# A change to a kernel

A Trainium2 kernel in Tile for eight cores. Each change is traced through the code before it is run; then its result is given, and at the end why.

## The inputs

From the reference program:

~~~python
kernel_name = 'mk_flamingo_gated_d1_seqx_r4_5f0d0f'
~~~

The reference program's inputs, by name, type and shape, before any split over the cores:

~~~text
x: bfloat16 [32, 112, 256]
ctx_1024: bfloat16 [32, 375, 256]
fside_Bx16_0: bfloat16 [32, 16]
g_xattn: bfloat16 [1]
g_ffn: bfloat16 [1]
L0_xattn_ln1_w: bfloat16 [256]
L0_xattn_ln1_b: bfloat16 [256]
L0_xattn_ln2_w: bfloat16 [256]
L0_xattn_ln2_b: bfloat16 [256]
L0_xattn_Wq: bfloat16 [256, 1024]
L0_xattn_Wkv: bfloat16 [256, 2048]
L0_xattn_Wout: bfloat16 [1024, 256]
L0_ffn_w1: bfloat16 [1024, 256]
L0_ffn_b1: bfloat16 [1024]
L0_ffn_w2: bfloat16 [256, 1024]
L0_ffn_b2: bfloat16 [256]
~~~

## The kernel

This version passes the check below.

~~~python
import concourse.bass as bass
import concourse.tile as tile
from concourse import mybir
from concourse.masks import make_identity
CORES = ("core_a", "core_b", "hbm")
BF = mybir.dt.bfloat16
F16 = mybir.dt.float16
F32 = mybir.dt.float32
AF = mybir.ActivationFunctionType
OP = mybir.AluOpType
AX = mybir.AxisListType
NB = 4
S = 112
L = 375
D = 256
H = 16
DH = 64
F = 1024
EPS = 1e-5
MAGIC = 1536.0
GPAD = 8 * S + 16
NWARM = 15
def input_shard_spec():
    return {
        "x": (CORES, None, None),
        "ctx_1024": (CORES, None, None),
        "fside_Bx16_0": (CORES, None),
        "L0_ffn_w1": (CORES, None),
        "L0_ffn_w2": (None, CORES),
    }
def kernel(tc: tile.TileContext, ins: dict, outs: list) -> None:
    nc = tc.nc
    x, ctx, fs = ins["x"], ins["ctx_1024"], ins["fside_Bx16_0"]
    Wq, Wkv, Wout = ins["L0_xattn_Wq"], ins["L0_xattn_Wkv"], ins["L0_xattn_Wout"]
    w1, w2 = ins["L0_ffn_w1"], ins["L0_ffn_w2"]
    out = outs[0]
    V, A, G, PE = nc.vector, nc.scalar, nc.gpsimd, nc.tensor
    with (
        tc.tile_pool(name="cst", bufs=1) as cst,
        tc.tile_pool(name="wk", bufs=2) as wk,
        tc.tile_pool(name="sm", bufs=4) as sm,
        tc.tile_pool(name="pq", bufs=2, space=bass.MemoryType.PSUM) as pq,
        tc.tile_pool(name="pg", bufs=4, space=bass.MemoryType.PSUM) as pg,
    ):
        cx = cst.tile([128, 12, D], BF, name="cx")
        cflat = ctx[:, :, :].rearrange("b l d -> (b l) d")
        xs = cst.tile([S, NB, D], BF, name="xs")
        wkv = cst.tile([128, 2, 2 * H * DH], BF, name="wkv")
        wq = cst.tile([128, 2, H * DH], BF, name="wq")
        w1l = cst.tile([128, D], BF, name="w1l")
        w2l = cst.tile([128, 2, 128], BF, name="w2l")
        wo = cst.tile([128, 8, D], BF, name="wo")
        prm = cst.tile([4, 128], BF, name="prm")
        prm2 = cst.tile([4, 128], BF, name="prm2")
        fsb = cst.tile([128, NB, H], BF, name="fsb")
        gts = cst.tile([128, 2], BF, name="gts")
        b1z = cst.tile([128, F], BF, name="b1z")
        G.memset(b1z[:], 0.0)
        b2b = cst.tile([128, D], BF, name="b2b")
        def load_ctx(g):
            hi = min(3, (1500 - g * 384) // 128)
            nc.sync.dma_start(
                out=cx[:, 3 * g:3 * g + hi, :],
                in_=cflat[g * 384:g * 384 + hi * 128, :].rearrange("(t p) d -> p t d", p=128),
            )
        def load_prm(i):
            nm = ["L0_xattn_ln1_w", "L0_xattn_ln1_b", "L0_xattn_ln2_w", "L0_xattn_ln2_b"][i]
            nc.sync.dma_start(out=(prm, prm2)[i // 2][2 * (i % 2):2 * (i % 2) + 2, :], in_=ins[nm][:].rearrange("(k p) -> k p", p=128))
        load_ctx(0)
        nc.scalar.dma_start(out=wkv[:, :, 0:1024], in_=Wkv[:, 0:1024].rearrange("(k p) n -> p k n", p=128))
        nc.sync.dma_start(out=xs[:], in_=x[:, :, :].rearrange("b s d -> s b d"))
        nc.scalar.dma_start(out=wq[:], in_=Wq[:, :].rearrange("(k p) n -> p k n", p=128))
        for i in range(4):
            load_prm(i)
        nc.sync.dma_start(out=fsb[:].rearrange("p b h -> p (b h)"), in_=fs[:, :].rearrange("b h -> (b h)").partition_broadcast(128))
        nc.scalar.dma_start(out=wkv[:, :, 1024:2048], in_=Wkv[:, 1024:2048].rearrange("(k p) n -> p k n", p=128))
        load_ctx(1)
        nc.sync.dma_start(out=gts[:, 0:1], in_=ins["g_xattn"][:].partition_broadcast(128))
        nc.sync.dma_start(out=gts[:, 1:2], in_=ins["g_ffn"][:].partition_broadcast(128))
        load_ctx(2)
        load_ctx(3)
        nc.sync.dma_start(out=cx[0:92, 11, :], in_=cflat[1408:1500, :])
        nc.sync.dma_start(out=wo[:], in_=Wout[:, :].rearrange("(k p) n -> p k n", p=128))
        nc.sync.dma_start(out=w1l[:], in_=w1[:, :])
        nc.sync.dma_start(out=w2l[:], in_=w2[:, :].rearrange("(k p) n -> p k n", p=128))
        nc.sync.dma_start(out=b1z[0:2, :], in_=ins["L0_ffn_b1"][:].partition_broadcast(2))
        nc.sync.dma_start(out=b2b[:], in_=ins["L0_ffn_b2"][:].partition_broadcast(128))
        pre = cst.tile([128, 1], F32, name="pre")
        V.memset(pre[:], 0.0)
        A.activation(pre[:], pre[:], AF.Exp)
        idb = cst.tile([128, 128], BF, name="idb")
        warm = cst.tile([128, 512], BF, name="warm")
        V.memset(warm[:], 0.0)
        wps2 = pq.tile([128, 2, 512], F32, name="wps", tag="qk")
        wps = wps2[:, 0, :]
        for i in range(NWARM):
            PE.matmul(wps, warm[:, 0:128], warm[:], start=True, stop=True)
        make_identity(nc, idb[:])
        mgc = cst.tile([128, 1], F32, name="mgc")
        V.memset(mgc[:], MAGIC)
        idh = cst.tile([128, 128], F16, name="idh")
        G.tensor_copy(idh[:], idb[:])
        ones = cst.tile([128, 128], F32, name="ones")
        V.memset(ones[:], 1.0)
        mhalf = cst.tile([128, 8], F32, name="mhalf")
        V.memset(mhalf[:], -0.5)
        pT = [[cst.tile([128, 3, GPAD], BF, name=f"pT{i}{g}") for g in range(2)] for i in range(NB)]
        vt = [cst.tile([128, 3, H, DH + 1], BF, name=f"vt{b}") for b in range(NB)]
        tg = cst.tile([128, 2], F32, name="tg")
        znT = cst.tile([128, 2, 1536], BF, name="znT")
        V.memset(znT[:, :, 1500:1536], 0.0)
        def rpow(dst, src, n):
            G.tensor_tensor(out=dst, in0=src, in1=mhalf[0:src.shape[0], 0:n], op=OP.pow)
        mvc = cst.tile([128, 12, 2], F32, name="mvc")
        rc = cst.tile([128, 12], F32, name="rc")
        zc = cx
        def ctx_stats(g):
            for t in range(3 * g, 3 * g + 3):
                n = 92 if t == 11 else 128
                st = sm.tile([128, 6], F32, name="stc")
                V.bn_stats(st[0:n, :], cx[0:n, t, :])
                V.bn_aggr(mvc[0:n, t, :], st[0:n, :])
            parts = [(3 * g, 3, 128)] if g < 3 else [(9, 2, 128), (11, 1, 92)]
            for (t0, nt, n) in parts:
                vv = sm.tile([128, 3], F32, name="vv")
                if g == 0:
                    V.tensor_scalar(vv[0:n, 0:nt], mvc[0:n, t0:t0 + nt, 1], EPS, None, op0=OP.add)
                else:
                    G.tensor_scalar(vv[0:n, 0:nt], mvc[0:n, t0:t0 + nt, 1], 1.0, EPS, op0=OP.mult, op1=OP.add)
                rpow(rc[0:n, t0:t0 + nt], vv[0:n, 0:nt], nt)
            yield
            for (t0, nt, n) in parts:
                if g:
                    nm = sm.tile([128, 3], F32, name="nm")
                    G.tensor_scalar(nm[0:n, 0:nt], mvc[0:n, t0:t0 + nt, 0], -1.0, 0.0, op0=OP.mult, op1=OP.add)
                    G.tensor_tensor(out=nm[0:n, 0:nt], in0=nm[0:n, 0:nt], in1=rc[0:n, t0:t0 + nt], op=OP.mult)
                for t in range(t0, t0 + nt):
                    if g == 0:
                        V.tensor_scalar(zc[0:n, t, :], cx[0:n, t, :], mvc[0:n, t, 0:1], rc[0:n, t:t + 1], op0=OP.subtract, op1=OP.mult)
                    else:
                        G.tensor_scalar(zc[0:n, t, :], cx[0:n, t, :], rc[0:n, t:t + 1], nm[0:n, t - t0:t - t0 + 1], op0=OP.mult, op1=OP.add)
        def ctx_T(g):
            for k in range(2):
                tp = pg.tile([128, 384], BF, name="tp", tag="g")
                w = 0
                for j in range(3):
                    t = 3 * g + j
                    n = 92 if t == 11 else 128
                    PE.transpose(tp[:, w:w + n], zc[0:n, t, k * 128:(k + 1) * 128], idb[0:n, 0:n])
                    w += n
                if g == 0 and k == 1:
                    A.activation(znT[:, k, 0:w], tp[:, 0:w], AF.Identity, scale=prc[:, k:k + 1], bias=prc[:, 2 + k:3 + k])
                else:
                    V.tensor_scalar(znT[:, k, g * 384:g * 384 + w], tp[:, 0:w], prc[:, k:k + 1], prc[:, 2 + k:3 + k], op0=OP.mult, op1=OP.add)
                yield
        prc = cst.tile([128, 8], F32, name="prc")
        def params(i):
            pp = wps2[:, 1, 8 * i:8 * i + 2].bitcast(BF)
            PE.transpose(pp, (prm, prm2)[i][:], idb[0:4, 0:4])
            V.tensor_copy(prc[:, 4 * i:4 * i + 4], pp)
        mvx = cst.tile([S, NB, 2], F32, name="mvx")
        zx = cst.tile([S, NB, D], BF, name="zx")
        zxT = cst.tile([128, 2, NB * S], BF, name="zxT")
        def xln():
            st6 = sm.tile([S, NB, 6], F32, name="st6")
            for b in range(2):
                V.bn_stats(st6[:, b, :], xs[:, b, :])
            yield
            for b in range(2, NB):
                V.bn_stats(st6[:, b, :], xs[:, b, :])
            for b in range(NB):
                V.bn_aggr(mvx[:, b, :], st6[:, b, :])
            ve = sm.tile([S, NB], F32, name="ve")
            V.tensor_scalar(ve[:], mvx[:, :, 1], 1.0 + EPS, EPS * EPS, op0=OP.mult, op1=OP.add)
            r2 = sm.tile([S, NB], F32, name="r2")
            rpow(r2[:], ve[:], NB)
            yield
            for b in range(NB):
                V.tensor_scalar(zx[:, b, :], xs[:, b, :], mvx[:, b, 0:1], r2[:, b:b + 1], op0=OP.subtract, op1=OP.mult)
                if b % 2:
                    yield
        qsh = cst.tile([128, 8, NB], F32, name="qsh")
        qsc = cst.tile([128, 8, NB], F32, name="qsc")
        def qparams():
            for half in range(2):
                sl = slice(half * 64, half * 64 + 64)
                V.tensor_copy(qsh[sl, :, :], fsb[sl, :, half::2].rearrange("p b t -> p t b"))
            V.tensor_scalar(qsc[:], qsh[:], 1.0, None, op0=OP.add)
        qT = cst.tile([128, 8, NB * S], BF, name="qT")
        qf = [cst.tile([128, 8, S], F32, name=f"qf{i}") for i in range(1)]
        def xT():
            for k in range(2):
                tp = pg.tile([128, NB * S], BF, name="tp", tag="g")
                for b in range(NB):
                    PE.transpose(tp[:, b * S:(b + 1) * S], zx[:, b, k * 128:(k + 1) * 128], idb[0:S, 0:S])
                V.tensor_scalar(zxT[:, k, :], tp[:], prc[:, 4 + k:5 + k], prc[:, 6 + k:7 + k], op0=OP.mult, op1=OP.add)
                yield
        def qproj(b):
            bank = [pg.tile([128, 512], F32, name="psq", tag="g")[:] for _ in range(2)]
            for m in range(8):
                for k in range(2):
                    PE.matmul(bank[m // 4][:, (m % 4) * S:(m % 4 + 1) * S], wq[:, k, m * 128:(m + 1) * 128],
                              zxT[:, k, b * S:(b + 1) * S], start=(k == 0), stop=(k == 1))
            if b == 0:
                for m in range(8):
                    qo, pi = qT[:, m, b * S:(b + 1) * S], bank[m // 4][:, (m % 4) * S:(m % 4 + 1) * S]
                    if m >= 4:
                        V.tensor_scalar(qo, pi, qsc[:, m, b:b + 1], qsh[:, m, b:b + 1], op0=OP.mult, op1=OP.add)
                    else:
                        A.activation(qo, pi, AF.Identity, scale=qsc[:, m, b:b + 1], bias=qsh[:, m, b:b + 1])
            else:
                f = qf[0]
                for a in range(2):
                    V.tensor_tensor(out=f[:, 4 * a:4 * a + 4, :], in0=bank[a][:, 0:4 * S].rearrange("p (m q) -> p m q", q=S),
                                    in1=qsc[:, 4 * a:4 * a + 4, b:b + 1].to_broadcast([128, 4, S]), op=OP.mult)
                G.tensor_tensor(out=qT[:, :, b * S:(b + 1) * S], in0=f[:], in1=qsh[:, :, b:b + 1].to_broadcast([128, 8, S]), op=OP.add)
            yield
        kT = [cst.tile([128, 8, 378], BF, name=f"kT{b}") for b in range(3)]
        kT.append(kT[0])
        def kproj(b):
            for m in range(8):
                ps = pg.tile([128, 378], F32, name="psk", tag="g")
                for k in range(2):
                    PE.matmul(ps[:], wkv[:, k, m * 128:(m + 1) * 128], znT[:, k, b * L:b * L + 378], start=(k == 0), stop=(k == 1))
                if m % 4 if b else m % 2:
                    V.tensor_copy(kT[b][:, m, :], ps[:])
                else:
                    A.copy(kT[b][:, m, :], ps[:])
                yield
        def vproj(b):
            for t in range(3):
                for n in range(2):
                    ps = pg.tile([128, 512], F32, name="psv", tag="g")
                    for k in range(2):
                        PE.matmul(ps[:], znT[:, k, b * L + 125 * t:b * L + 125 * t + 128],
                                  wkv[:, k, 1024 + n * 512:1024 + (n + 1) * 512], start=(k == 0), stop=(k == 1))
                    src = ps[:].rearrange("p (h d) -> p h d", d=DH)
                    if t == 2 or b > 0 and n:
                        A.copy(vt[b][:, t, 8 * n:8 * n + 8, 0:DH], src)
                    else:
                        V.tensor_copy(vt[b][:, t, 8 * n:8 * n + 8, 0:DH], src)
                    yield
        x1 = cst.tile([S, NB, D], F32, name="x1")
        last_exp = []
        def qk_exp(b):
            P = pT[b]
            for g in range(2):
                for t in range(3):
                    qk = pq.tile([128, 2, 512], F32, name="qk", tag="qk")
                    for j in range(4):
                        m = 4 * g + j
                        for par in range(2):
                            sl = slice(par * 64, par * 64 + 64)
                            PE.matmul(qk[:, par, j * S:(j + 1) * S], kT[b][sl, m, 125 * t:125 * t + 128],
                                      qT[sl, m, b * S:(b + 1) * S], start=True, stop=True)
                    e = A.activation(
                        P[g][0:125, t, 0:8 * S].rearrange("p (j r q) -> p r j q", r=2, q=S),
                        qk[0:125, :, 0:4 * S].rearrange("p r (j q) -> p r j q", q=S),
                        AF.Exp, scale=0.125)
                    last_exp[:] = [e]
                    yield
        rsall = cst.tile([S, NB, H], F32, name="rsall")
        def av_out(b):
            P = pT[b]
            at = wk.tile([S, H, DH], BF, name="at")
            for g in range(2):
                av = pq.tile([128, 2, 512], F32, name="av", tag="qk")
                for i in range(8):
                    for t in range(3):
                        PE.matmul(av[:, i // 4, (i % 4) * 65:(i % 4) * 65 + 65], P[g][0:125, t, i * S:i * S + 128],
                                  vt[b][0:125, t, 8 * g + i, :], start=(t == 0), stop=(t == 2))
                    if i == 3:
                        yield
                a4 = av[0:S, :, 0:260].rearrange("p a (h d) -> p a h d", d=DH + 1)
                rs = rsall[:, b, 8 * g:8 * g + 8].rearrange("p (a h u) -> p a h u", a=2, u=1)
                V.reciprocal(rs, a4[:, :, :, DH:DH + 1])
                V.tensor_tensor(out=at[:, 8 * g:8 * g + 8, :].rearrange("p (a h) d -> p a h d", a=2), in0=a4[:, :, :, 0:DH],
                                in1=rs.to_broadcast([S, 2, 4, DH]), op=OP.mult)
                yield
            tp = pg.tile([128, 8 * S], BF, name="tpa", tag="g")
            for m in range(8):
                PE.transpose(tp[:, m * S:(m + 1) * S], at[:, 2 * m:2 * m + 2, :].rearrange("p h d -> p (h d)"), idb[0:S, 0:S])
            aT = wk.tile([128, 8 * S], BF, name="aT")
            V.tensor_copy(aT[:], tp[:])
            yield
            po = pg.tile([S, D], F32, name="po", tag="g")
            for m in range(8):
                PE.matmul(po[:], aT[:, m * S:(m + 1) * S], wo[:, m, :], start=(m == 0), stop=(m == 7))
            V.scalar_tensor_tensor(out=x1[:, b, :], in0=po[:], scalar=tg[0:S, 0:1], in1=xs[:, b, :], op0=OP.mult, op1=OP.add)
            yield
        wall = cst.tile([128, 8, 512], BF, name="wall")
        wsall = cst.tile([128, 8, 2], F32, name="wsall")
        ws = cst.tile([128, 2], F32, name="ws")
        wloc = cst.tile([128, 512], BF, name="wloc")
        wdq = cst.tile([128, 2], F32, name="wdq")
        wsc = cst.tile([128, 2], F32, name="wsc")
        wcf = cst.tile([128, 3], F32, name="wcf")
        junk = cst.tile([128, F], BF, name="junk")
        def wabs():
            A.activation(junk[:, 0:D], w1l[:], AF.Abs, accum_out=ws[:, 0:1])
            A.activation(junk[:, 0:D], w2l[:].rearrange("p k f -> p (k f)"), AF.Abs, accum_out=ws[:, 1:2])
            gather(wsall[:], ws[:], 4)
            yield
        def wquant():
            red = sm.tile([128, 2], F32, name="red")
            V.tensor_reduce(red[:], wsall[:].rearrange("p r i -> p i r"), axis=AX.X, op=OP.add)
            pt = pg.tile([128, 2], F32, name="pt", tag="g")
            PE.matmul(pt[:], ones[:], red[:], start=True, stop=True)
            V.tensor_scalar(wdq[:], pt[:], 1.0 / (D * F), 1e-5, op0=OP.mult, op1=OP.max)
            V.reciprocal(wsc[:], wdq[:])
            wh = cst.tile([128, 512], F16, name="wh")
            V.tensor_scalar(wh[:, 0:D], w1l[:], wsc[:, 0:1], MAGIC, op0=OP.mult, op1=OP.add)
            V.tensor_scalar(wh[:, D:2 * D], w2l[:].rearrange("p k f -> p (k f)"), wsc[:, 1:2], MAGIC, op0=OP.mult, op1=OP.add)
            V.tensor_scalar(wh[:], wh[:], MAGIC - 1.0, MAGIC + 1.0, op0=OP.max, op1=OP.min)
            yield
            tp = pg.tile([128, 512], F16, name="tpw", tag="g")
            for k in range(4):
                PE.transpose(tp[:, k * 128:(k + 1) * 128], wh[:, k * 128:(k + 1) * 128], idh[:])
            V.tensor_scalar(wloc[:], tp[:], MAGIC, None, op0=OP.subtract)
            gather(wall[:], wloc[:], 5)
            V.tensor_scalar(wcf[:, 0:1], wsc[:, 0:1], 127.0, None, op0=OP.mult)
            V.tensor_scalar(wcf[:, 1:2], wdq[:, 0:1], 1.0 / 127.0, None, op0=OP.mult)
            V.tensor_scalar(wcf[:, 2:3], wdq[:, 1:2], 1.0 / 127.0, tg[:, 1:2], op0=OP.mult, op1=OP.mult)
            yield
        oloc = [cst.tile([S, D], BF, name=f"oloc{b}") for b in range(NB)]
        tb2 = cst.tile([128, D], F32, name="tb2")
        icT = [cst.tile([128, S], BF, name=f"icT{i}") for i in range(2)]
        for i in range(2):
            G.memset(icT[i][:], 0.0)
        def ffn(b):
            st = sm.tile([S, 6], F32, name="fst")
            mv = sm.tile([S, 2], F32, name="fmv")
            V.bn_stats(st[:], x1[:, b, :])
            V.bn_aggr(mv[:], st[:])
            c = sm.tile([S, 8], F32, name="fc")
            G.tensor_scalar(c[:, 0:1], mv[:, 1:2], 1.0 + EPS, EPS * EPS, op0=OP.mult, op1=OP.add)
            rpow(c[:, 3:4], c[:, 0:1], 1)
            xc = wk.tile([S, D], F32, name="xc")
            V.tensor_scalar(xc[:], x1[:, b, :], mv[:, 0:1], None, op0=OP.subtract)
            V.tensor_reduce(c[:, 4:5], xc[:], axis=AX.X, op=OP.max, apply_absolute_value=True)
            yield
            V.tensor_scalar(c[:, 4:5], c[:, 4:5], c[:, 3:4], 1e-5, op0=OP.mult, op1=OP.max)
            V.reciprocal(c[:, 5:6], c[:, 4:5])
            V.tensor_scalar(c[:, 6:7], c[:, 5:6], 127.0, c[:, 3:4], op0=OP.mult, op1=OP.mult)
            icb = sm.tile([S, 2], BF, name="icb")
            G.tensor_tensor(out=c[:, 2:3], in0=c[:, 5:6], in1=wcf[0:S, 0:1], op=OP.mult)
            G.tensor_tensor(out=icb[:, 0:1], in0=c[:, 5:6], in1=wcf[0:S, 0:1], op=OP.mult)
            G.tensor_tensor(out=icb[:, 1:2], in0=c[:, 2:3], in1=icb[:, 0:1], op=OP.subtract)
            G.tensor_tensor(out=c[:, 7:8], in0=c[:, 4:5], in1=wcf[0:S, 1:2], op=OP.mult)
            xqh = wk.tile([S, D], F16, name="xqh")
            V.tensor_scalar(xqh[:], xc[:], c[:, 6:7], MAGIC, op0=OP.mult, op1=OP.add)
            yield
            tp = pg.tile([128, 3 * S], F16, name="tpx", tag="g")
            for k in range(2):
                PE.transpose(tp[:, k * S:(k + 1) * S], xqh[:, k * 128:(k + 1) * 128], idh[0:S, 0:S])
            tpb = tp[0:2, 2 * S:3 * S].bitcast(BF)
            PE.transpose(tpb, icb[:], idb[0:S, 0:S])
            xqT = wk.tile([128, 2 * S], BF, name="xqT")
            V.tensor_scalar(xqT[:], tp[:, 0:2 * S], MAGIC + 127.0, MAGIC, op0=OP.min, op1=OP.subtract)
            A.copy(icT[b % 2][0:2, :], tpb)
            yield
            h = wk.tile([S, F], F32, name="h")
            d = sm.tile([S, 8], F32, name="fd")
            ps = pq.tile([S, F], F32, name="ps1", tag="qk")
            for n in range(2):
                po = ps[:, n * 512:(n + 1) * 512]
                for k in range(2):
                    PE.matmul(po, xqT[:, k * S:(k + 1) * S], wall[:, 4 * n:4 * n + 4, k * 128:(k + 1) * 128], start=(k == 0), stop=False)
                PE.matmul(po, icT[b % 2][:], b1z[:, n * 512:(n + 1) * 512], start=False, stop=True)
            ge = A.activation(h[:], ps[:], AF.Gelu, scale=c[:, 7:8])
            tc.add_manual_dep(ge.ins, last_exp[0].ins.name,
                              mybir.DependencyInfo(mybir.DependencyClass.NoSync, mybir.DependencyReason.DATA), reason="one table switch")
            A.activation(junk[0:S, :], h[:], AF.Square, accum_out=d[:, 0:1])
            V.tensor_reduce(d[:, 1:2], h[:], axis=AX.X, op=OP.max, apply_absolute_value=True)
            yield
            G.tensor_scalar(d[:, 0:1], d[:, 0:1], 1.0 / F, EPS, op0=OP.mult, op1=OP.add)
            rpow(d[:, 2:3], d[:, 0:1], 1)
            yield
            V.tensor_scalar(d[:, 3:4], d[:, 1:2], d[:, 2:3], 1e-5, op0=OP.mult, op1=OP.max)
            V.reciprocal(d[:, 4:5], d[:, 3:4])
            V.tensor_scalar(d[:, 5:6], d[:, 4:5], 127.0, d[:, 2:3], op0=OP.mult, op1=OP.mult)
            hqh = wk.tile([S, F], F16, name="hqh")
            if b == NB - 1:
                V.tensor_scalar(hqh[:], h[:], d[:, 5:6], MAGIC, op0=OP.mult, op1=OP.add)
            else:
                A.activation(hqh[:], h[:], AF.Identity, scale=d[:, 5:6], bias=mgc[0:S, :])
            G.tensor_tensor(out=d[:, 6:7], in0=d[:, 3:4], in1=wcf[0:S, 2:3], op=OP.mult)
            xb = wk.tile([S, D], F32, name="xb")
            G.tensor_tensor(out=xb[:], in0=x1[:, b, :], in1=tb2[0:S, :], op=OP.add)
            yield
            tp = pg.tile([128, 8 * S], F16, name="tph", tag="g")
            for m in range(8):
                PE.transpose(tp[:, m * S:(m + 1) * S], hqh[:, m * 128:(m + 1) * 128], idh[0:S, 0:S])
            hqT = wk.tile([128, 8 * S], BF, name="hqT")
            V.tensor_scalar(hqT[:], tp[:], MAGIC + 127.0, MAGIC, op0=OP.min, op1=OP.subtract)
            yield
            po = pg.tile([S, D], F32, name="po2", tag="g")
            for m in range(8):
                PE.matmul(po[:], hqT[:, m * S:(m + 1) * S], wall[:, m, 256:512], start=(m == 0), stop=(m == 7))
            V.scalar_tensor_tensor(out=oloc[b][:], in0=po[:], scalar=d[:, 6:7], in1=xb[:], op0=OP.mult, op1=OP.add)
            yield
        def chain(*gens):
            for g in gens:
                yield from g
        def merge(main, fill, n):
            acc = 0.0
            for _ in main:
                acc += n
                while acc >= 1.0:
                    acc -= 1.0
                    next(fill, None)
            for _ in fill:
                pass
        def run(*gens):
            for g in gens:
                for _ in g:
                    pass
        every = cst.tile([S, NB, 8, D], BF, name="every")
        with tc.collective(replica_groups=[list(range(8))], shared_outs=[every[:], wall[:], wsall[:]], sems=NB + 2) as cc:
            def gather(dst, src, k):
                inc = cc.remote_dma_broadcast_einops(dst, src, remote_sem=cc.sems[k], repeat="R p f -> S p R f")
                cc.wait_inc(cc.sems[k], inc, acquire=[dst])
            def send(b):
                gather(every[:, b], oloc[b][:], b)
                nc.sync.dma_start(out=out[:, :, :].rearrange("(r b) s d -> b s r d", b=NB)[b], in_=every[:, b])
            ET = mybir.EngineType
            with tc.manual_schedule(engines={ET.PE, ET.Activation, ET.DVE}):
                c0 = ctx_stats(0)
                next(c0)
                xg = xln()
                next(xg)
                run(c0)
                next(xg)
                c0t = ctx_T(0)
                params(0)
                next(c0t)
                run(c0t)
                for i in range(4):
                    PE.matmul(wps, warm[:, 0:128], warm[:], start=True, stop=True)
                params(1)
                run(xg)
                kg = kproj(0)
                next(kg), next(kg), next(kg), next(kg)
                xt = xT()
                next(xt)
                run(xt)
                qparams()
                run(kg)
                run(qproj(0))
                c1 = ctx_stats(1)
                next(c1)
                run(c1)
                for b in range(NB):
                    G.memset(vt[b][:, :, :, DH:DH + 1], 1.0)
                for i in range(NB):
                    for g in range(2):
                        G.memset(pT[i][g][:, :, 8 * S:GPAD], 0.0)
                q0 = qk_exp(0)
                next(q0), next(q0)
                A.activation(tg[:], gts[:], AF.Tanh)
                run(wabs())
            merge(q0, chain(vproj(0), qproj(1), ctx_T(1), ctx_stats(2), kproj(1), ctx_T(2)), 20 / 4)
            merge(qk_exp(1), chain(kproj(2), qproj(2), ctx_stats(3), ctx_T(3)), 13 / 6)
            merge(qk_exp(2), chain(kproj(3), qproj(3), wquant()), 11 / 6)
            V.tensor_scalar(tb2[:], b2b[:], tg[:, 1:2], None, op0=OP.mult)
            merge(qk_exp(3), chain(av_out(0), vproj(1)), 12 / 6)
            def va(b, v=True):
                if v:
                    yield from vproj(b)
                yield from av_out(b)
            merge(va(1, False), ffn(0), 4 / 6)
            send(0)
            merge(va(2), ffn(1), 9 / 12)
            send(1)
            merge(va(3), ffn(2), 8 / 12)
            send(2)
            run(ffn(3))
            send(3)
~~~

## The check

Each version is built for the chip and then run in the instruction-level simulator with its race detector on. The run must end, and the outputs must be finite and agree with the reference within bounds. A version can fail by a data race, a semaphore race, a deadlock, NaN or inf, wrong values, a read of memory that it has not written, or a refusal by the build. The simulator fills memory that was never written with NaN and refuses most reads of bytes that still belong to an earlier tile. Tile gives a tile its slot at its first write; tiles of one tag take their slots in the order in which the code first writes them, while other ready work may be reordered; a deadlock over slots is found when the kernel is built.

## Change 1, to the kernel above

~~~diff
--- before.py
+++ after.py
@@ -123,19 +123,19 @@
             parts = [(3 * g, 3, 128)] if g < 3 else [(9, 2, 128), (11, 1, 92)]
             for (t0, nt, n) in parts:
                 vv = sm.tile([128, 3], F32, name="vv")
-                if g == 0:
+                if g <= 1:
                     V.tensor_scalar(vv[0:n, 0:nt], mvc[0:n, t0:t0 + nt, 1], EPS, None, op0=OP.add)
                 else:
                     G.tensor_scalar(vv[0:n, 0:nt], mvc[0:n, t0:t0 + nt, 1], 1.0, EPS, op0=OP.mult, op1=OP.add)
                 rpow(rc[0:n, t0:t0 + nt], vv[0:n, 0:nt], nt)
             yield
             for (t0, nt, n) in parts:
-                if g:
+                if g > 1:
                     nm = sm.tile([128, 3], F32, name="nm")
                     G.tensor_scalar(nm[0:n, 0:nt], mvc[0:n, t0:t0 + nt, 0], -1.0, 0.0, op0=OP.mult, op1=OP.add)
                     G.tensor_tensor(out=nm[0:n, 0:nt], in0=nm[0:n, 0:nt], in1=rc[0:n, t0:t0 + nt], op=OP.mult)
                 for t in range(t0, t0 + nt):
-                    if g == 0:
+                    if g <= 1:
                         V.tensor_scalar(zc[0:n, t, :], cx[0:n, t, :], mvc[0:n, t, 0:1], rc[0:n, t:t + 1], op0=OP.subtract, op1=OP.mult)
                     else:
                         G.tensor_scalar(zc[0:n, t, :], cx[0:n, t, :], rc[0:n, t:t + 1], nm[0:n, t - t0:t - t0 + 1], op0=OP.mult, op1=OP.add)
@@ -235,7 +235,7 @@
                         PE.matmul(ps[:], znT[:, k, b * L + 125 * t:b * L + 125 * t + 128],
                                   wkv[:, k, 1024 + n * 512:1024 + (n + 1) * 512], start=(k == 0), stop=(k == 1))
                     src = ps[:].rearrange("p (h d) -> p h d", d=DH)
-                    if t == 2 or b > 0 and n:
+                    if (2 * t + n not in (0, 1)) if b == 0 else (2 * t + n not in (1, 3)):
                         A.copy(vt[b][:, t, 8 * n:8 * n + 8, 0:DH], src)
                     else:
                         V.tensor_copy(vt[b][:, t, 8 * n:8 * n + 8, 0:DH], src)
@@ -263,25 +263,23 @@
         def av_out(b):
             P = pT[b]
             at = wk.tile([S, H, DH], BF, name="at")
-            for g in range(2):
-                av = pq.tile([128, 2, 512], F32, name="av", tag="qk")
-                for i in range(8):
+            for h0, nh in ((0, 6), (6, 5), (11, 5)):
+                av = pg.tile([128, 6, DH + 1], F32, name="av", tag="g")
+                for i in range(nh):
+                    h = h0 + i
                     for t in range(3):
-                        PE.matmul(av[:, i // 4, (i % 4) * 65:(i % 4) * 65 + 65], P[g][0:125, t, i * S:i * S + 128],
-                                  vt[b][0:125, t, 8 * g + i, :], start=(t == 0), stop=(t == 2))
-                    if i == 3:
-                        yield
-                a4 = av[0:S, :, 0:260].rearrange("p a (h d) -> p a h d", d=DH + 1)
-                rs = rsall[:, b, 8 * g:8 * g + 8].rearrange("p (a h u) -> p a h u", a=2, u=1)
-                V.reciprocal(rs, a4[:, :, :, DH:DH + 1])
-                V.tensor_tensor(out=at[:, 8 * g:8 * g + 8, :].rearrange("p (a h) d -> p a h d", a=2), in0=a4[:, :, :, 0:DH],
-                                in1=rs.to_broadcast([S, 2, 4, DH]), op=OP.mult)
+                        PE.matmul(av[:, i, :], P[h // 8][0:125, t, (h % 8) * S:(h % 8) * S + 128],
+                                  vt[b][0:125, t, h, :], start=(t == 0), stop=(t == 2))
+                rs = rsall[:, b, h0:h0 + nh].unsqueeze(2)
+                V.reciprocal(rs, av[0:S, 0:nh, DH:DH + 1])
+                V.tensor_tensor(out=at[:, h0:h0 + nh, :], in0=av[0:S, 0:nh, 0:DH],
+                                in1=rs.to_broadcast([S, nh, DH]), op=OP.mult)
                 yield
             tp = pg.tile([128, 8 * S], BF, name="tpa", tag="g")
             for m in range(8):
                 PE.transpose(tp[:, m * S:(m + 1) * S], at[:, 2 * m:2 * m + 2, :].rearrange("p h d -> p (h d)"), idb[0:S, 0:S])
             aT = wk.tile([128, 8 * S], BF, name="aT")
-            V.tensor_copy(aT[:], tp[:])
+            A.copy(aT[:], tp[:])
             yield
             po = pg.tile([S, D], F32, name="po", tag="g")
             for m in range(8):
@@ -371,8 +369,8 @@
             tc.add_manual_dep(ge.ins, last_exp[0].ins.name,
                               mybir.DependencyInfo(mybir.DependencyClass.NoSync, mybir.DependencyReason.DATA), reason="one table switch")
             A.activation(junk[0:S, :], h[:], AF.Square, accum_out=d[:, 0:1])
+            yield
             V.tensor_reduce(d[:, 1:2], h[:], axis=AX.X, op=OP.max, apply_absolute_value=True)
-            yield
             G.tensor_scalar(d[:, 0:1], d[:, 0:1], 1.0 / F, EPS, op0=OP.mult, op1=OP.add)
             rpow(d[:, 2:3], d[:, 0:1], 1)
             yield
@@ -447,32 +445,61 @@
                 qparams()
                 run(kg)
                 run(qproj(0))
-                c1 = ctx_stats(1)
-                next(c1)
-                run(c1)
                 for b in range(NB):
                     G.memset(vt[b][:, :, :, DH:DH + 1], 1.0)
                 for i in range(NB):
                     for g in range(2):
                         G.memset(pT[i][g][:, :, 8 * S:GPAD], 0.0)
-                q0 = qk_exp(0)
-                next(q0), next(q0)
+                def go(g, n=1):
+                    for _ in range(n):
+                        next(g, None)
+                q = [qk_exp(b) for b in range(NB)]
+                k = [kg] + [kproj(b) for b in range(1, NB)]
+                v = [vproj(b) for b in range(NB)]
+                a = [av_out(b) for b in range(NB)]
+                f = [ffn(b) for b in range(NB)]
+                cs = [ctx_stats(g) for g in range(1, 4)]
+                go(cs[0])
+                go(q[0], 2)
+                run(qproj(1))
+                run(cs[0])
+                go(v[0]), go(q[0]), go(v[0]), go(q[0]), go(v[0])
+                ct = ctx_T(1)
+                go(ct), go(v[0]), run(ct)
                 A.activation(tg[:], gts[:], AF.Tanh)
                 run(wabs())
-            merge(q0, chain(vproj(0), qproj(1), ctx_T(1), ctx_stats(2), kproj(1), ctx_T(2)), 20 / 4)
-            merge(qk_exp(1), chain(kproj(2), qproj(2), ctx_stats(3), ctx_T(3)), 13 / 6)
-            merge(qk_exp(2), chain(kproj(3), qproj(3), wquant()), 11 / 6)
-            V.tensor_scalar(tb2[:], b2b[:], tg[:, 1:2], None, op0=OP.mult)
-            merge(qk_exp(3), chain(av_out(0), vproj(1)), 12 / 6)
-            def va(b, v=True):
-                if v:
-                    yield from vproj(b)
-                yield from av_out(b)
-            merge(va(1, False), ffn(0), 4 / 6)
-            send(0)
-            merge(va(2), ffn(1), 9 / 12)
-            send(1)
-            merge(va(3), ffn(2), 8 / 12)
-            send(2)
-            run(ffn(3))
-            send(3)
+                go(q[0])
+                go(cs[1])
+                go(k[1], 2)
+                go(v[0]), go(q[0])
+                go(cs[2])
+                go(k[1], 2)
+                run(v[0])
+                run(cs[1]), run(cs[2])
+                merge(chain(q[1], q[2], q[3]), chain(k[1], ctx_T(2), qproj(2), k[2], ctx_T(3), qproj(3), k[3], wquant()), 11 / 6)
+                V.tensor_scalar(tb2[:], b2b[:], tg[:, 1:2], None, op0=OP.mult)
+                for b in range(-1, NB):
+                    A1 = a[b + 1] if b + 1 < NB else iter(())
+                    V2 = v[b + 2] if b + 2 < NB else iter(())
+                    F0 = f[b] if b >= 0 else iter(())
+                    Fm = f[b - 1] if b >= 1 else iter(())
+                    F1 = f[b + 1] if b + 1 < NB else iter(())
+                    go(A1, 2)
+                    go(Fm)
+                    go(A1)
+                    go(V2, 2)
+                    go(A1)
+                    go(V2, 2)
+                    run(A1)
+                    go(Fm)
+                    go(F0)
+                    go(F1)
+                    go(F0)
+                    run(Fm)
+                    if b >= 1:
+                        send(b - 1)
+                    go(F1)
+                    run(V2)
+                    go(F0)
+                run(f[3])
+                send(3)
~~~

### Trace

1. The hunks, in order.
 - `ctx_stats`: group 1 moves from G to V (`g <= 1`). Touches `mvc`, `rc`, `vv`, `cx`; group 1 no longer makes `nm`.
 - `vproj`: a new A/V split for evacuating `psv` into `vt`.
 - `av_out`: three head groups (6, 5, 5) in one-bank `av` tiles of pool `pg`, tag "g", replacing two-bank `pq` tiles; `aT` is copied by A.
 - `ffn`: a `yield` moves above the `tensor_reduce` into `d[:, 1:2]`.
 - Driver: one hand-made order, then `merge(chain(q[1], q[2], q[3]), chain(k[1], ctx_T(2), qproj(2), k[2], ctx_T(3), qproj(3), k[3], wquant()), 11 / 6)`, then a loop over `a`, `v`, `f` and `send`.

2. `ctx_stats(1)`: does V have everything it needs? `mvc` and `rc` for tiles 3..5 are written before the `yield`, and the second part reads `mvc[0:n, t, 0:1]` and `rc[0:n, t:t + 1]`. All operands are in SBUF and F32 or BF, the same form as group 0. `nm` is read only in the G branch, which now has g > 1, where it is also written. Closed.

3. `vproj`: with b == 0, (t, n) at 2t+n = 0, 1 goes to V and 2..5 to A; with b > 0, 1 and 3 go to V and the rest to A. Each case is evacuated exactly once. Both engines may read PSUM. Closed.

4. `av_out`: `av` is `[128, 6, 65]` F32 = 390 words = 1560 bytes, within a 2 KiB bank. `P[h // 8][..., (h % 8) * S ...]` for h = 0, 7, 8, 15 gives group 0 offsets 0 and 784, then group 1 offsets 0 and 784. The 128-wide read at 784 ends at 912 = `GPAD`, whose tail `G.memset(pT[i][g][:, :, 8 * S:GPAD], 0.0)` fills. The head groups cover 0..5, 6..10 and 11..15. Heads in one bank run their start/stop triples one after another on disjoint columns, so a later start clears only bits of finished sums; the PSUM page says the bits are cleared, not the data. The reciprocal and the multiply each take one PSUM input. `pq` still holds 2 x 2 banks and `pg` 4, together 8. Closed.

5. `ffn`: `d[:, 1:2]` is still written before the chunk that reads it (`d[:, 3:4]`), and `h` before the reduce. Closed.

6. Driver before the merge. `q[0]` gets 2+1+1+1+1 = 6 steps, with `kT[0]` full from `run(kg)`. `v[0]` reads `znT` columns up to 377, all below 384 from `ctx_T(0)`. `k[1]` reads 375..752, covered to 767 by `ctx_T(1)`, which is run first. `go(k[1], 2)` twice leaves m = 0..3 of `kT[1]` written. `run(cs[1]), run(cs[2])` finish the normalised context. `qproj(1)` is run. Closed.

7. The merge runs each main step before its fill. The fill items, by `next`, are: 1-4 `k[1]` m = 4..7; 5-6 `ctx_T(2)`; 7 `qproj(2)`; 8-15 `k[2]` m = 0..7; 16-17 `ctx_T(3)`; 18 `qproj(3)`; 19-26 `k[3]` m = 0..7; 27-28 `wquant`. Main steps 1-6 are `q[1]`, 7-12 `q[2]`, 13-18 `q[3]`. The first three steps of each `q` read m = 0..3 and the last three m = 4..7.
 Needs: item 4 before main step 4, item 11 before step 7, item 15 before step 10, item 22 before step 13, item 26 before step 16.

8. Is item 11 issued after six main steps? Ideally 6 x 11/6 = 11 exactly, with no margin. `acc` is a Python float, so the rounding decides. Let u = 2^-52. 11 x 2^52 leaves remainder 2 on division by 6, so the stored value is 11/6 - u/3.
 - Step 1: acc 11/6 - u/3; one fill; left 5/6 - u/3.
 - Step 2: 16/6 - 2u/3, an even multiple of u, so exact in [2, 4); two fills (3); left 2/3 - 2u/3.
 - Step 3: 2.5 - u, a tie that rounds to 2.5; two fills (5); left 0.5.
 - Step 4: 14/6 - u/3, an odd multiple of u congruent to 1 mod 4, so the tie goes down to 14/6 - 4u/3; two fills (7); left 1/3 - 4u/3.
 - Step 5: 13/6 - 5u/3, again 1 mod 4, down to 13/6 - 8u/3; two fills (9); left 1/6 - 8u/3.
 - Step 6: 2 - 3u, exact below 2. `while acc >= 1.0` fires once, leaving 1 - 3u, below 1. Total 10, not 11.
 Main step 4 had five fills behind it, so `q[1]` is sound.

9. With ten fills, `k[2]` has done items 8, 9, 10: m = 0, 1, 2. Main step 7 then runs `q[2]` with g = 0, t = 0, and at j = 3 it issues `PE.matmul(qk[:, par, j * S:(j + 1) * S], kT[b][sl, m, 125 * t:125 * t + 128], ...)` with b = 2, m = 3. The first write of `kT[2][:, 3, :]` is item 11, issued only after main step 7.
 Could another writer have filled it? `kT` has its own tile for b = 2 in `cst`, bufs=1; only `kT.append(kT[0])` aliases, and that is for b = 3. `kproj(2)` is the only writer. Could the scheduler put the write first? Dependencies come from the order in which the code accesses the tile, so the later write is a write after a read and waits for the matmul. The stationary operand is therefore bytes never written, NaN-filled in the simulator, on every schedule.

10. The same arithmetic continued: step 7 brings the total to 12, step 8 to 14, step 9 to 16 (item 15 is in time), step 10 to 18, step 11 to 20. Step 12 reaches 2 - 7u and gives one fill: 21. `q[3]` at step 13 needs item 22, m = 3 of `k[3]`. It would read `kT[0]` m = 3 still holding batch 0's keys: a second fault, finite and wrong, met later.

11. The final loop. `f[0]` gets chunks 1 and 2 at b = -1, 3 to 5 at b = 0, 6 and 7 at b = 1, then `send(0)`. `f[3]` ends in `run(f[3])` before `send(3)`. `v[b + 2]` is finished one pass before `a[b + 2]`. `wcf` and `wall` come from `wquant`, which the merge's trailing loop completes. No further fault appears here.

12. Ranking: first and certain is the read of `kT[2][:, 3, 0:128]` before any write; second is the stale `kT[0]` m = 3. The bytes of the first are NaN-filled in the simulator, so a NaN report is the nearest alternative label. The forecast is a failure by a read of never-written memory.

Verdict before the run: it reads memory that it has not written, or goes out of bounds (chance of passing: 4 in 100).

### Result

The version read memory that it had not written, or went out of bounds.

~~~text
concourse.bass_interp.WorkerFailure: Worker process crashed during simulation: 3 (exit code 1), 5 (exit code 1), 7 (exit code 1)
Worker 3 raised RuntimeError: Attempt to read data for sbuf tensor kT2_205 (id: 52) accessed memory that's uninitialized
(The other workers' errors are in this exception's `raised`, and on stderr.)
~~~

## Trying a fix

Steps 8 and 9 found it: the message's sbuf tensor kT2_205 is `kT[2]`, whose m = 3 keys `q[2]` reads at main step 7 behind only ten fills. Step 10's stale `kT[0]` is the same slip. An exact rate of 2 supplies both margins; another order is unnecessary.

~~~diff
--- before.py
+++ after.py
@@ -477,5 +477,5 @@
                 run(v[0])
                 run(cs[1]), run(cs[2])
-                merge(chain(q[1], q[2], q[3]), chain(k[1], ctx_T(2), qproj(2), k[2], ctx_T(3), qproj(3), k[3], wquant()), 11 / 6)
+                merge(chain(q[1], q[2], q[3]), chain(k[1], ctx_T(2), qproj(2), k[2], ctx_T(3), qproj(3), k[3], wquant()), 12 / 6)
                 V.tensor_scalar(tb2[:], b2b[:], tg[:, 1:2], None, op0=OP.mult)
                 for b in range(-1, NB):
~~~

The rate 12 / 6 is exactly 2.0, so 6, 12, 18, 24 and 30 fills are due before main steps 4, 7, 10, 13 and 16, against needs of 4, 11, 15, 22 and 26. The list ends at 28. `wquant` now comes at step 14, after its gather was announced. `k[3]` still rewrites `kT[0]` after `q[0]`. The final loop, unrun until now, is the remaining risk; its chunk counts close, so a pass is likely. Chance of passing: 88 in 100.

The patched version passed the check.

The run confirms that 2.0 orders the fills in time and that the final loop is sound in the simulator; the patched version was not run on a chip. The patch cures the fault at its cause. It gives up the 11/6 spacing: the fill list, `wquant` included, ends at main step 14. One more `go(k[1])` before the `merge` would, by the code, also bring both slices in time at the old rate.

## Why change 1 failed

The rule comes from the code: a `qk_exp(b)` trip must be issued after the `kproj(b)` trips that write the `m` slices it reads. Inside the joined `merge`, only the fill list and the rate keep that order.

In the first kernel each `merge` drained its fill, so `kproj(2)` was complete before `qk_exp(2)` began.

By the code a chip would be harmed too (not run): heads 6 and 7 of batch 2 would use leftover SBUF bytes as their first 125 keys, since main step 8 comes after item 11.

The trace in hindsight. The forecast was right. Step 8 decided it, by carrying the rounding of `acc` to 10 fills, and step 9 found the slice read early. The recount agrees through all twelve steps, 2 - 7u and 21 fills included.

Step 11 is false in two places. The first is "6 and 7 at b = 1, then `send(0)`". `ffn` has eight yields, and `run(Fm)` also takes chunk 8 before `send(0)`. The second is that the trailing loop of `merge` completes `wquant`: its two items are fills 27 and 28, and the count goes from 21 after step 12 to 27 after step 15 with two more fills due at step 16, so the main loop runs both and the trailing loop finds nothing left. The step's conclusion stands.

Step 10's second fault, `q[3]` reading batch 0's keys in `kT[0]` at m = 3, follows from the code but was not reached in the failing run. The patched version lacks it: 24 fills precede step 13. The passing run also settles, for the simulator, the regrouped `av` banks.

To carry over. When separate drained merges are joined into one whose order rests on a fractional rate, count the fills issued before each main step that first needs one. Where the ideal count equals the need exactly, carry out the floating-point additions, because rounding can lose a fill.
